# A change to a kernel

A Trainium2 kernel in raw Bass. Each change is traced through the code before it is run; then its result is given, and at the end why.

## The inputs

From the reference program:

~~~python
kernel_name = 'mk_xattn_seq_d4_seqx_r8_47b00c'
~~~

The reference program's inputs, by name, type and shape:

~~~text
x: float32 [16, 56, 256]
ctx_1024: float32 [16, 1500, 128]
pos_1xS: int32 [1, 56]
mask_BxS2_bk0: bool [16, 1500]
mask_BxS_ik0: int32 [16, 56]
L0_xattn_W_mem: float32 [256, 128]
L0_xattn_W_gate: float32 [256, 512]
L0_xattn_b_gate: float32 [256]
L0_xattn_norm_w: float32 [256]
L1_xattn_ln_q_g: float32 [256]
L1_xattn_ln_q_b: float32 [256]
L1_xattn_Wq: float32 [256, 1024]
L1_xattn_Wkv: float32 [128, 2048]
L1_xattn_Wo: float32 [1024, 256]
L1_xattn_attn_gate: float32 [1]
L1_xattn_ln_ff_g: float32 [256]
L1_xattn_ln_ff_b: float32 [256]
L1_xattn_W1: float32 [256, 1024]
L1_xattn_W2: float32 [1024, 256]
L1_xattn_ff_gate: float32 [1]
L2_xattn_ln_in_w: float32 [256]
L2_xattn_ln_post_attn_w: float32 [256]
L2_xattn_ln_post_cross_w: float32 [256]
L2_xattn_v_qkv: float32 [256, 768]
L2_xattn_l_qkv: float32 [256, 768]
L2_xattn_v_dense: float32 [256, 256]
L2_xattn_l_dense: float32 [256, 256]
L2_xattn_cq_w: float32 [256, 128]
L2_xattn_ckv_w: float32 [128, 256]
L2_xattn_cdense_w: float32 [128, 256]
L2_xattn_v_gate: float32 [256, 688]
L2_xattn_v_up: float32 [256, 688]
L2_xattn_v_down: float32 [688, 256]
L2_xattn_l_gate: float32 [256, 688]
L2_xattn_l_up: float32 [256, 688]
L2_xattn_l_down: float32 [688, 256]
L3_xattn_ln_q_g: float32 [256]
L3_xattn_ln_q_b: float32 [256]
L3_xattn_Wq: float32 [256, 1024]
L3_xattn_Wkv: float32 [128, 2048]
L3_xattn_Wo: float32 [1024, 256]
L3_xattn_attn_gate: float32 [1]
L3_xattn_ln_ff_g: float32 [256]
L3_xattn_ln_ff_b: float32 [256]
L3_xattn_W1: float32 [256, 1024]
L3_xattn_W2: float32 [1024, 256]
L3_xattn_ff_gate: float32 [1]
~~~

## The kernel

This version passes the check below. Parts that the changes do not touch are left out, as marked.

~~~python
import numpy as np
import concourse.bass as bass
from concourse import mybir
from concourse.alu_op_type import AluOpType as ALU
from contextlib import ExitStack
F32 = mybir.dt.float32
F32R = mybir.dt.float32r
BF16 = mybir.dt.bfloat16
U8 = mybir.dt.uint8
I32 = mybir.dt.int32
ACT = mybir.ActivationFunctionType
AX = mybir.AxisListType
B, S, D, C, KEYS = 16, 56, 256, 128, 1500
PAD = 64
NT = B * PAD // 128
HEADS = 16
HQ = HEADS * S
RT = HQ // 128
KP, KT = 125, 12
CH = 3
CHK = KEYS // CH
DH = 64
INNER = HEADS * DH
FF = 4 * D
HD2, CHD = 16, 8
II = 688
IT = [(i, min(128, II - i)) for i in range(0, II, 128)]
VECTORS = [f"L{l}_{n}" for l in (1, 3) for n in ("ln_q_g", "ln_q_b", "ln_ff_g", "ln_ff_b")] + [
    "L2_ln_in_w", "L2_ln_post_attn_w", "L2_ln_post_cross_w"]
BIG = 3.3895313892515355e38
# ... lines 31 to 38 stand in the diff
        self.sem, self.n = sem, 0
    def step(self, by=1):
        self.n += by
        return self.sem, self.n
class Passed:
    def __init__(self, e):
        self.e, self.most = e, {}
    def wait_ge(self, sem, value):
        if value > self.most.get(sem.name, 0):
            self.most[sem.name] = value
            self.e.wait_ge(sem, value)
# ... lines 50 to 58 left out
def tokens(arr, k, half):
    return arr[:, k, :].rearrange("p (b q) -> p b q", b=B)[:, HALF * half:HALF * half + HALF, 0:S]
def real(ap):
    return ap.rearrange("p (b q) -> p b q", q=S)
def build(nc, io, out):
    with ExitStack() as ctx:
        def sem(name):
            return ctx.enter_context(nc.semaphore(name))
        def sbuf(name, width, dt=F32, scope=ctx):
            return scope.enter_context(nc.sbuf_tensor(name, [128, width], dt))[:, :]
        psum = [ctx.enter_context(nc.psum_tensor(f"bank{i}", [128, 512], F32)) for i in range(8)]
# ... lines 70 to 77 stand in the diff
        vecs = sbuf("vectors", 2 * len(VECTORS))
        gates = sbuf("gates", 4)
        mv = sbuf("stats", NT * 6).rearrange("p (t s) -> p t s", t=NT)
        mean_var = sbuf("mean_var", NT * 2).rearrange("p (t s) -> p t s", t=NT)
        st = sbuf("row_stats", 8 * NT).rearrange("p (a t) -> p a t", t=NT)
        expert = sbuf("expert", 2 * NT).rearrange("p (a t) -> p a t", t=NT)
        rope = sbuf("rope", 2 * HD2)
        causal = sbuf("causal", S)
        head8 = sbuf("head8", HEADS)
        head16 = sbuf("head16", 8)
        mx = sbuf("row_max", 4 * 8).rearrange("p (a c) -> p a c", a=4)
        self_st = sbuf("self_stats", 2 * 3 * 16).rearrange("p (i k c) -> p i k c", i=2, k=3)
        dense = ExitStack()
        XT = sbuf("x_T", 4 * B * PAD, scope=dense).rearrange("p (k n) -> p k n", k=4)
        A = sbuf("area", 12 * B * PAD, scope=dense)
        W = sbuf("weights", 10240, scope=dense)
        small = sbuf("small", 640, scope=dense)
        dense.close()
# ... lines 96 to 107 stand in the diff
        def vec(name, k):
            c = 2 * VECTORS.index(name) + k
            return vecs[:, c:c + 1]
        def head_queries(half, h):
            return QO[:, HALF * half:HALF * half + HALF, S * h:S * h + S]
        l0_p_T = [A[:, i * 3072:(i + 1) * 3072].rearrange("p (k c) -> p k c", k=KT) for i in range(2)]
        l0_scores = [A[:, 6144 + i * KEYS:6144 + (i + 1) * KEYS] for i in range(2)]
        l0_zeros = A[:, 9144:9144 + KEYS]
        L0W = W[:, 8192:10240]
        w_mem = L0W[:, 0:2 * C].rearrange("p (k c) -> p k c", k=2)
# ... lines 118 to 121 left out
        x0T = XT[:, 0:2, :].rearrange("p k (b q) -> p k b q", b=B)
        kt0 = [QO_flat[:, i * KEYS:(i + 1) * KEYS] for i in range(4)]
        kn0 = [QO_flat[:, 4 * KEYS + i * KT * C:4 * KEYS + (i + 1) * KT * C] for i in range(4)]
        at0 = 4 * KEYS + 4 * KT * C
        q0T_flat = QO_flat[:, at0:at0 + B * PAD]
        q0T = q0T_flat.rearrange("p (b q) -> p b q", b=B)
        mcT = QO_flat[:, at0 + B * PAD:at0 + 2 * B * PAD]
        mc_nat = A[:, 0:2048].rearrange("p (t d) -> p t d", t=NT)
        fused = A[:, 2048:4096].rearrange("p (t d) -> p t d", t=NT)
        junk = A[:, 4096:4352]
        XN = A[:, 8192:12288].rearrange("p (k t d) -> p k t d", k=2, t=NT)
        g_wq, g_wkT = w3(0, 2, INNER), w3(2048, 8, C)
        g_wo, g_w1, g_w2 = w3(4096, 8, D), w3(6144, 2, FF), w3(8192, 8, D)
        qT = A[:, 0:8 * B * S].rearrange("p (j n) -> p j n", j=8)
        aoT = A[:, 0:8 * B * PAD].rearrange("p (j n) -> p j n", j=8)
# ... lines 137 to 141 left out
        wcq, wckT, wcv, wcd = w3(8960, 2, C), W[:, 9216:9344], value_w[:, 0:C], value_w[:, C:C + D]
# ... lines 143 to 155 left out
        cqT = A[:, 0:B * S]
        WM = A[:, 1024:3072].rearrange("p (h c) -> p h c", h=HEADS)
        CV_flat = A[:, 0:HEADS * (C + CHD)]
        CV = A[:, 0:HEADS * C].rearrange("p (h c) -> p h c", h=HEADS)
        cx_flat = A[:, 3072:3072 + B * PAD]
        cxT = cx_flat.rearrange("p (k n) -> p k n", k=1)
        HT = A.rearrange("p (x n) -> p x n", x=12)
        s_join = sem("s_join")
        s_w = {n: sem(f"s_w_{n}") for n in ("l0", "l0b", "l1a", "l1b", "l2q", "l2t", "l2a", "l2b", "l3a", "l3b")}
        s_const, s_out = sem("s_const"), sem("s_out")
        s_zeroed = sem("s_zeroed")
        s_made, s_emptied_act, s_emptied_dve = sem("s_made"), sem("s_emptied_act"), sem("s_emptied_dve")
        prod = Products(s_made, {"act": s_emptied_act, "dve": s_emptied_dve})
# ... lines 169 to 181 stand in the diff
        s_types = sem("s_types")
        s_flags, s_rope, s_rot, s_rot_sum = sem("s_flags"), sem("s_rope"), sem("s_rotated"), sem("s_rotated_sum")
        s_sq, s_ssc, s_s1, s_se = (sem(f"s_self_{n}") for n in ("q", "scores", "shifted", "exp"))
        s_s2, s_stp, s_scp, s_scx, s_sco = (
            sem(f"s_self_{n}") for n in ("normed", "transposed", "copied", "sums", "out"))
        s_ctx, s_wm, s_cv, s_silu = sem("s_ctx_split"), sem("s_wm"), sem("s_cv"), sem("s_silu")
        def join(e, on, n):
            e.drain().then_inc(s_join, 1)
            on.wait_ge(s_join, ENGINES * n)
# ... lines 191 to 196 left out
        class Norm:
            def __init__(self, kind, masked, first=None):
                self.kind, self.masked = kind, masked
                self.g = self.bias = None
                if first is None:
                    self.bn = [stat_steps.step() for _ in range(NT)] if kind == "layer" else None
                    self.stat = [stat_steps.step() for _ in range(NT)]
# ... lines 204 to 206 left out
                self.mask = [row_steps.step() for _ in range(2)] if masked else []
                self.rows = [[row_steps.step() for _ in range(NT)]]
                if masked:
                    self.rows.append([row_act_steps.step() for _ in range(NT)])
                self.parts = {}
            def transposes(self, who):
                for m in range(2 if self.masked else 1):
                    for h in range(2):
                        for k in range(2):
                            self.parts[m, h, k] = prod.take(who)
# ... lines 217 to 271 left out
        J = {"q0": 1, "l0": 2, "fused": 3, "l1q": 4, "l1": 5, "l1ff": 6, "flags": 7, "qkv": 8, "self": 9,
             "l2q": 10, "l2": 11, "l2post": 12, "mlp": 13, "l3q": 14, "l3": 15, "l3ff": 16}
# ... lines 274 to 286 left out
        def dve_rows(e, on, n):
            on.wait_ge(*n.stat[NT - 1])
            src, eps, scale = ((mean_var[:, :, 1], 1e-5, 1.0) if n.kind == "layer"
                               else (st[:, 3, :], 1e-6, 1.0 / D))
            e.tensor_scalar(st[:, 0, :], src, scale, eps, ALU.mult, ALU.add).then_inc(s_row, 1)
# ... lines 292 to 294 left out
            if n.masked:
                for m in range(2):
                    e.tensor_tensor(st[:, 4 + m, :], st[:, 2, :], expert[:, m, :], ALU.mult).then_inc(s_row, 1)
                on.wait_ge(*n.mask[0])
# ... lines 299 to 306 left out
        def dve_norm_out(e, on, n):
            for (m, h, k), i in n.parts.items():
                on.wait_ge(*prod.made[i])
                e.tensor_scalar(XT[:, 2 * m + k, 512 * h:512 * h + 512], bank(i)[:, :], vec(n.g, k), None,
                                ALU.mult).then_inc(s_emptied_dve, 1)
# ... lines 312 to 314 left out
        def act_masked_rows(e, on, n):
            on.wait_ge(*n.mask[1])
# ... lines 317 to 326 left out
        def dve_stats(e, on, n, t):
# ... lines 328 to 331 left out
            else:
                e.tensor_tensor_reduce(
                    out=XN[:, 1, t, :], in0=X[:, t, :], in1=X[:, t, :], scale=1.0, scalar=0.0,
                    op0=ALU.mult, op1=ALU.add, accum_out=st[:, 3, t:t + 1]).then_inc(s_stat, 1)
# ... lines 336 to 347 left out
        def empty(e, on, i, me, dst, src, scale):
# ... lines 349 to 351 left out
            if me == "act":
                e.activation(dst, src, ACT.Copy, scale=scale).then_inc(s_emptied_act, 1)
            else:
                e.tensor_scalar(dst, src, scale, None, ALU.mult).then_inc(s_emptied_dve, 1)
# ... lines 356 to 373 left out
        ctx_rows = io["ctx"].rearrange("b (p k) c -> b p (k c)", p=KP)
        def sp_l0_keysT(e, on):
            for b in range(B):
                if b >= 4:
                    on.wait_ge(s_sc, 3 * ((b - 4) // 2 + 1))
                e.dma_start(kt0[b % 4], io["ctxT"][b]).then_inc(s_l0_kt[b % 4], 16)
        def act_l0_keys(e, on, u):
            for b in (2 * u, 2 * u + 1):
                if u >= 2:
                    on.wait_ge(s_pv, u - 1)
                for lo, hi in ((0, 112), (112, KP)):
                    e.dma_start(kn0[b % 4][lo:hi, :], ctx_rows[b, lo:hi, :]).then_inc(s_l0_kn[b % 4], 16)
        def pe_l0(e, on):
            for s in range(L0U + 2):
# ... lines 388 to 396 left out
                if s >= 2:
# ... lines 398 to 400 left out
                    on.wait_ge(s_ov, u - 1)
# ... lines 402 to 409 left out
                    x.then_inc(s_pv, 1)
# ... lines 411 to 423 left out
        def l0_evacuate(e, on, u, c, done):
            on.wait_ge(s_tr, 3 * u + c + 1)
            on.wait_ge(s_pv, u - 1)
            dst = l0_p_T[u % 2][0:KP, 4 * c:4 * c + 4, 0:128]
            src = psum[3 + c][0:KP, :].rearrange("p (k r) -> p k r", k=4)
# ... lines 429 to 444 left out
        def dve_l0(e, on):
            for s in range(L0U + 2):
                if s < L0U:
                    for c in range(CH):
# ... lines 449 to 451 left out
                        e.tensor_tensor_reduce(
                            out=l0_scores[s % 2][:, c * CHK:(c + 1) * CHK], in0=psum[c][:, 0:CHK],
                            in1=l0_zeros[:, c * CHK:(c + 1) * CHK], scale=1.0, scalar=-BIG,
                            op0=ALU.add, op1=ALU.max, accum_out=mx[:, s % 2, c:c + 1]).then_inc(s_mx, 1)
# ... lines 456 to 458 left out
                if s >= 2:
                    u = s - 2
                    on.wait_ge(s_pv, u + 1)
                    e.tensor_copy(mcT[:, 128 * u:128 * u + 128], psum[6 + u % 2][:, 0:128]).then_inc(s_ov, 1)
                if s < L0U:
# ... lines 464 to 466 left out
                    e.tensor_scalar(l0_scores[s % 2], l0_scores[s % 2], mx[:, s % 2, 5:6], None,
                                    ALU.mult).then_inc(s_l0_norm, 1)
# ... lines 469 to 473 left out
        def sp_l0_gate(e, on):
            on.wait_ge(s_join, ENGINES * J["l0"])
            w = s_w["l0b"]
            e.dma_start(w_memT, io["W_memT"]).then_inc(w, 16)
            e.dma_start(w_gateT, io["W_gateT"].rearrange("(k p) n -> p k n", p=128)).then_inc(w, 16)
            e.dma_start(b_gate, io["b_gate"].to_broadcast([128, D])).then_inc(w, 16)
            e.dma_start(norm_w, io["norm_w"].to_broadcast([128, D])).then_inc(w, 16)
            e.dma_start(X, io["x"]).then_inc(w, 16)
            e.dma_start(vecs, io["vectors"]).then_inc(s_const, 16)
            e.dma_start(gates, io["gates"].to_broadcast([128, 4])).then_inc(s_const, 16)
# ... lines 484 to 501 left out
        def act_l0_gate(e, on):
# ... lines 503 to 506 left out
            for t, i in enumerate(gate_prod):
                on.wait_ge(*prod.emptied[i])
                e.activation(fused[:, t, :], fused[:, t, :], ACT.Sigmoid).then_inc(s_sig, 1)
            act_root(e, on, l0_var)
            join(e, on, J["fused"])
        def pool_l0_gate(e, on):
            on.wait_ge(s_w["l0b"], 80)
            for t in range(NT):
                on.wait_ge(*prod.emptied[mc_prod[t]])
                on.wait_ge(s_sig, t + 1)
                e.tensor_tensor(fused[:, t, :], fused[:, t, :], mc_nat[:, t, :], ALU.mult).then_inc(s_fuse, 1)
                on.wait_ge(s_fuse, 2 * t + 1)
                e.tensor_tensor(fused[:, t, :], fused[:, t, :], X[:, t, :], ALU.add).then_inc(s_fuse, 1)
            join(e, on, J["fused"])
        def dve_l0_gate(e, on):
# ... lines 522 to 524 left out
            def square_sums(t):
# ... lines 526 to 528 left out
                e.tensor_tensor_reduce(
                    out=junk, in0=fused[:, t, :], in1=fused[:, t, :], scale=1.0, scalar=0.0,
                    op0=ALU.mult, op1=ALU.add, accum_out=st[:, 3, t:t + 1]).then_inc(s_stat, 1)
            for t, i in enumerate(gate_prod):
                on.wait_ge(*prod.made[i])
                e.tensor_tensor(fused[:, t, :], bank(i)[:, 0:D], b_gate, ALU.add).then_inc(s_emptied_dve, 1)
# ... lines 535 to 538 left out
            e.tensor_scalar(st[:, 0, :], st[:, 3, :], 1.0 / D, 1e-6, ALU.mult, ALU.add).then_inc(s_row, 1)
# ... lines 540 to 542 left out
            for t in range(NT):
                e.scalar_tensor_tensor(X[:, t, :], fused[:, t, :], st[:, 2, t:t + 1], norm_w, ALU.mult,
                                       ALU.mult).then_inc(s_row, 1)
# ... lines 546 to 548 left out
        def sp_gated_a(e, on, l):
            w = s_w[f"l{l}a"]
            e.dma_start(g_wq, io[f"L{l}_Wq"].rearrange("(k p) n -> p k n", p=128)).then_inc(w, 16)
            e.dma_start(g_wkT, io[f"L{l}_WkT"].rearrange("(k p) n -> p k n", p=128)).then_inc(w, 16)
            e.dma_start(value_w, io[f"L{l}_Wkv"][:, INNER:2 * INNER]).then_inc(w, 16)
        def sp_gated_b(e, on, l):
            w = s_w[f"l{l}b"]
            e.dma_start(g_wo, io[f"L{l}_Wo"].rearrange("(k p) n -> p k n", p=128)).then_inc(w, 16)
            e.dma_start(g_w1, io[f"L{l}_W1"].rearrange("(k p) n -> p k n", p=128)).then_inc(w, 16)
            e.dma_start(g_w2, io[f"L{l}_W2"].rearrange("(k p) n -> p k n", p=128)).then_inc(w, 16)
# ... lines 559 to 600 left out
        class Cross:
            def __init__(self, n, masked):
                self.n, self.masked = n, masked
                self.u0, self.g0, self.b0 = n * U, n * G, n * B
                self.masks = sum(1 for x in (True, False, True)[:n] if x) * B
                self.zeros = sum(1 for x in (True, False, True)[:n] if not x)
            def scores(self, u, c):
                return s_sc, 3 * (L0U + self.u0 + u) + c + 1
# ... lines 609 to 618 left out
            def high(self, u, c):
                return s_eh, 3 * (self.u0 + u) + c + 1
            def low(self, u, c):
                return s_el, 3 * (self.u0 + u) + c + 1
            def spread(self, g):
                return s_sp, self.g0 + g + 1
            def inverse(self, g):
# ... lines 626 to 639 stand in the diff
                return s_mb, self.masks + self.zeros + (b if self.masked else 0) + 1
            def first(self, k):
                return s_fl, 7 * self.n + k + 1
            def first_high(self, k):
                return s_fh, 7 * self.n + k + 1
            def keysT(self, b, c):
                return s_kt, 2 * (self.n * (B - 1) * CH + (b - 1) * CH + c + 1)
            def keys(self, b, c):
                return s_kn, 2 * (self.n * (B - 1) * CH + (b - 1) * CH + c + 1)
            def q(self, g):
# ... lines 650 to 684 stand in the diff
                    on.wait_ge(*layers[x.n - 1].mask(B - 1))
                else:
                    on.wait_ge(*layers[0].mask(B - 1))
            keysT(0), keys(0), mask(0)
            keysT(1), mask(1), keys(1)
            for b in range(2, B):
                keysT(b), keys(b), mask(b)
# ... lines 692 to 698 stand in the diff
                    if u:
                        on.wait_ge(*x.maxima(u - 1, c))
                    cols = slice(c * CHK, (c + 1) * CHK)
                    for n, (i, j) in enumerate(((0, 0), (0, 1), (1, 0))):
                        m = e.matmul(psum[c][:, 0:CHK], QSs[i][g % 2][:, lo:lo + 128],
                                     KTs[j][b % 2][:, cols], start=(n == 0), stop=(n == 2))
# ... lines 705 to 720 stand in the diff
                on.wait_ge(*x.exp(u))
                for c in range(CH):
                    if u:
                        on.wait_ge(*x.low(u - 1, c))
                    for k in range(4):
                        m = e.transpose(psum[3 + c][0:KP, 128 * k:128 * k + 128],
                                        SB[u % 2][:, (4 * c + k) * KP:(4 * c + k + 1) * KP], ident)
                    m.then_inc(s_tr, 1)
            def spread(g):
                us = units_of(g)
                if g >= 2:
                    on.wait_ge(*x.o_out(g - 2))
                for i, u in enumerate(us):
                    on.wait_ge(*x.recip(u))
                    m = e.transpose(psum[6 + g % 2][:, 128 * i:128 * i + 128],
                                    mx[:, u % 4, 5:6].to_broadcast([128, 128]), ident)
                m.then_inc(s_sp, 1)
            for s in range(U + 3):
                if s < U:
                    scores(s)
                for g, part, of in work_of(s):
                    sums(g, part, of)
                if 1 <= s <= U:
                    transposes(s - 1)
                    if units_of(group_of(s - 1))[-1] == s - 1:
                        spread(group_of(s - 1))
        def act_cross(e, on, x):
            def first_high(k, dst, src, sem, value):
                on.wait_ge(sem, value)
# ... lines 750 to 767 stand in the diff
                        on.wait_ge(*x.transposed(u, c))
                        e.copy(PTs[0][g % 2][0:KP, 4 * c:4 * c + 4, lo:lo + 128],
                               psum[3 + c][0:KP, :].rearrange("p (k r) -> p k r", k=4)).then_inc(s_eh, 1)
                    if units_of(g)[-1] == u:
                        n = 128 * len(units_of(g))
                        on.wait_ge(*x.spread(g))
                        if g >= 2:
                            on.wait_ge(*x.o_out(g - 2))
                        e.copy(inverse[g % 2][:, 0:n], psum[6 + g % 2][:, 0:n]).then_inc(s_in, 1)
                if s < U:
                    on.wait_ge(*x.negmax(s))
                    e.activation(SB[s % 2], SB[s % 2], ACT.Exp, bias=mx[:, s % 4, 3:4],
                                 accum_out=mx[:, s % 4, 4:5]).then_inc(s_ex, 1)
        def dve_cross(e, on, x):
            def first_low(k, dst, src, high):
                on.wait_ge(*x.first_high(k))
# ... lines 784 to 796 stand in the diff
                on.wait_ge(*x.mask(b))
                if u >= 2:
                    on.wait_ge(*x.transposed(u - 2, 2))
                    on.wait_ge(*x.exp(u - 2))
                for c in range(CH):
                    on.wait_ge(*x.scores(u, c))
                    e.tensor_tensor_reduce(
                        out=SB[u % 2][:, c * CHK:(c + 1) * CHK], in0=psum[c][:, 0:CHK],
                        in1=mb[:, c * CHK:(c + 1) * CHK], scale=1.0, scalar=-BIG,
                        op0=ALU.add, op1=ALU.max, accum_out=mx[:, u % 4, c:c + 1]).then_inc(s_mx, 1)
                on.wait_ge(*x.maxima(u, 2))
                e.tensor_reduce(mx[:, u % 4, 3:4], mx[:, u % 4, 0:3], AX.X, ALU.max, negate=True).then_inc(s_nx, 1)
            def o_out(g):
# ... lines 810 to 825 stand in the diff
                u = s - 1
                if 0 <= u < U:
                    on.wait_ge(*x.exp(u))
                    if u >= 4:
                        on.wait_ge(*x.spread(group_of(u - 4)))
                    e.reciprocal(mx[:, u % 4, 5:6], mx[:, u % 4, 4:5]).then_inc(s_rc, 1)
                for g, part, of in work_of(s):
                    if part == of - 1:
# ... lines 834 to 844 stand in the diff
        def pool_cross(e, on, x):
            def cut(high, low, src, sem, value, moving=False):
                if moving:
                    e.tensor_copy(high, src).then_inc(sem, 1)
                else:
                    e.tensor_scalar(high, src, 1.0, 1.0, ALU.mult, ALU.mult).then_inc(sem, 1)
                on.wait_ge(sem, value - 1)
                e.tensor_tensor(low, src, high.bitcast(F32), ALU.subtract).then_inc(sem, 1)
            def keysT(b, c):
                cols = slice(c * CHK, (c + 1) * CHK)
# ... lines 855 to 867 stand in the diff
                if g >= 2:
                    on.wait_ge(*x.scores(units_of(g - 2)[-1], 2))
                cut(QSs[0][g % 2][:, 0:n], QSs[1][g % 2][:, 0:n], QO[:, g // NG, lo:lo + n], *x.q(g), moving=True)
            def mask(b):
                on.wait_ge(*x.mask_loaded(b))
                if b >= 2:
                    on.wait_ge(*x.maxima((b - 1) * RT - 1, 2))
                e.tensor_scalar(MB[b % 2], mask_raw, -1.0, BIG, ALU.add, ALU.mult).then_inc(s_mb, 1)
            if not x.masked:
                e.memset(MB[0], 0.0).then_inc(s_mb, 1)
            else:
# ... lines 879 to 891 stand in the diff
            wb = s_w[f"l{g.l}b"]
            for (j, half), i in g.value.items():
                bank_free(on, i)
                for hh in range(2):
                    h = 2 * j + hh
                    x = e.matmul(bank(i)[64 * hh:64 * hh + 64, 0:HALF * S], value_w[:, DH * h:DH * h + DH],
                                 head_queries(half, h), start=True, stop=True)
# ... lines 899 to 903 left out
            for t, i in enumerate(g.wo):
# ... lines 905 to 918 left out
            for t, i in enumerate(g.down):
# ... lines 920 to 943 left out
        def pool_zero_pads(e, k):
            e.memset(A.rearrange("p (x q) -> p x q", q=PAD)[:, 0:k * B, S:PAD], 0.0).then_inc(s_zeroed, 1)
# ... lines 946 to 949 left out
        def sp_experts(e, on):
            for m, n in enumerate("vl"):
                e.dma_start(wqkv[:, 2 * m:2 * m + 2, :],
                            io[f"L2_{n}_qkv"].rearrange("(k p) n -> p k n", p=128)).then_inc(s_w["l2q"], 16)
                e.dma_start(wden[:, 2 * m:2 * m + 2, :],
                            io[f"L2_{n}_dense"].rearrange("(k p) n -> p k n", p=128)).then_inc(s_w["l2q"], 16)
            e.dma_start(types, io["types"]).then_inc(s_types, 16)
            e.dma_start(pos[0:S, :], io["pos"].to_broadcast([S, S])).then_inc(s_types, 16)
            e.dma_start(table[0:S, :], io["rope"]).then_inc(s_types, 16)
            e.dma_start(tidx[0:S, :], io["index"]).then_inc(s_types, 16)
            e.dma_start(head16, io["head16"]).then_inc(s_types, 16)
            e.dma_start(head8, io["head8"]).then_inc(s_types, 16)
            e.dma_start(causal, io["causal"]).then_inc(s_types, 16)
        def sp_l2a(e, on):
            on.wait_ge(s_join, ENGINES * J["l1ff"])
            w = s_w["l2a"]
            e.dma_start(wcq, io["L2_cq_w"].rearrange("(k p) n -> p k n", p=128)).then_inc(w, 16)
            e.dma_start(wckT, io["L2_ckT"]).then_inc(w, 16)
            e.dma_start(wcv, io["L2_ckv_w"][:, C:2 * C]).then_inc(w, 16)
            e.dma_start(wcd, io["L2_cdense_w"]).then_inc(w, 16)
        def dve_flags(e, on):
# ... lines 971 to 973 left out
            e.tensor_tensor(expert[:, 0, :], st[:, 6, :], st[:, 7, :], ALU.mult).then_inc(s_flags, 1)
# ... lines 975 to 999 left out
        def pe_qkv(e, on):
            pe_transposes(e, on, in_norm)
            norm_out(on, in_norm)
            on.wait_ge(s_w["l2q"], 64)
# ... lines 1004 to 1034 left out
        def dve_qkv(e, on):
# ... lines 1036 to 1038 left out
            for t in range(NT):
# ... lines 1040 to 1044 left out
                e.tensor_tensor(rotA[t % 2].rearrange("p (h c) -> p h c", c=HD2), qk, cb, ALU.mult).then_inc(s_rot, 1)
# ... lines 1046 to 1053 left out
        def pool_qkv(e, on):
            for t in range(NT):
                on.wait_ge(s_rot, 2 * t + 2)
                on.wait_ge(*prod.emptied[qk_prod[t]])
                e.tensor_tensor(rotA[t % 2], rotA[t % 2], rotB[t % 2], ALU.add).then_inc(s_rot_sum, 1)
            join(e, on, J["qkv"])
        def pe_self(e, on):
            def scores(i):
                on.wait_ge(s_sq, 4 * i + 4)
                on.wait_ge(s_s1, 4 * (i - 2) + 2)
                for b in range(2):
                    for j in range(8):
                        x = e.matmul(
                            psum[6 * (i % 2) + b][:, 64 * j:64 * j + S],
                            QB[i % 2][:, b, j // 4, 2 * (j % 4):2 * (j % 4) + 2, :].rearrange("p h q -> p (h q)"),
                            QKT[:, 2 + j // 4, 128 * i + 64 * b:128 * i + 64 * b + S], start=True, stop=True)
                x.then_inc(s_ssc, 1)
# ... lines 1071 to 1077 left out
            def sums(i):
                on.wait_ge(s_scp, 2 * i + 2)
                on.wait_ge(s_sco, 2 * i)
                for b in range(2):
                    for h in range(HEADS):
                        x = e.matmul(psum[4 + b][64 * b:64 * b + 64, HD2 * h:HD2 * h + HD2],
                                     ST[64 * b:64 * b + S, h // 2, 64 * (h % 2):64 * (h % 2) + 64],
                                     V[64 * b:64 * b + S, i, HD2 * h:HD2 * h + HD2], start=True, stop=True)
                x.then_inc(s_scx, 1)
# ... lines 1087 to 1097 left out
        def pool_self(e, on):
            for i in range(NT):
                on.wait_ge(s_ssc, i - 1)
                for b in range(2):
                    for k in range(2):
                        e.tensor_tensor(
# ... lines 1104 to 1106 left out
                            ALU.mult).then_inc(s_sq, 1)
# ... lines 1108 to 1112 left out
        def dve_self(e, on):
            def shift(i):
# ... lines 1115 to 1117 left out
                for b in range(2):
                    e.tensor_tensor(
# ... lines 1120 to 1122 left out
                        ALU.add).then_inc(s_s1, 1)
# ... lines 1124 to 1127 left out
            def normalise(i):
                rows = SS[i % 2][:, :, :, 0:S]
                on.wait_ge(s_se, i + 1)
                e.tensor_reduce(self_stat(i, 1), rows, AX.X, ALU.add).then_inc(s_s2, 1)
# ... lines 1132 to 1134 left out
                e.tensor_tensor(rows, rows, self_spread(self_stat(i, 2)), ALU.mult).then_inc(s_s2, 1)
# ... lines 1136 to 1141 left out
        def act_self(e, on):
            def copies(i):
                on.wait_ge(s_stp, i + 1)
                on.wait_ge(s_scx, i)
                for n in range(2):
                    e.copy(ST[:, 4 * n:4 * n + 4, :],
                           psum[2 + n][:, :].rearrange("p (j r) -> p j r", j=4)).then_inc(s_scp, 1)
            def outputs(i):
                on.wait_ge(s_scx, i + 1)
                for b in range(2):
                    e.copy(CN[64 * b:64 * b + 64, i, :], psum[4 + b][64 * b:64 * b + 64, 0:D]).then_inc(s_sco, 1)
# ... lines 1153 to 1193 left out
        def dve_l2q(e, on):
            for m in range(2):
                for t in range(NT):
                    e.tensor_scalar(XN[:, m, t, :], CN[:, t, :], expert[:, m, t:t + 1], None,
                                    ALU.mult).then_inc(s_ctx, 1)
# ... lines 1199 to 1205 left out
            e.tensor_tensor(
                WM, wckT.rearrange("p (o c) -> p o c", o=1).to_broadcast([128, HEADS, C]),
                head8.rearrange("p (h o) -> p h o", o=1).to_broadcast([128, HEADS, C]), ALU.mult).then_inc(s_wm, 1)
# ... lines 1209 to 1221 left out
        def sp_l2b(e, on):
            on.wait_ge(s_join, ENGINES * J["l2"])
            w = s_w["l2b"]
            for m, x in enumerate("vl"):
                for n, name in enumerate(("gate", "up")):
                    at = 4 * m + 2 * n
                    e.dma_start(wgu[:, at:at + 2, :],
                                io[f"L2_{x}_{name}"].rearrange("(k p) n -> p k n", p=128)).then_inc(w, 16)
                e.dma_start(wdown[:, 6 * m:6 * m + 5, :],
                            io[f"L2_{x}_down"][0:640, :].rearrange("(k p) n -> p k n", p=128)).then_inc(w, 16)
                e.dma_start(wdown[0:II - 640, 6 * m + 5, :], io[f"L2_{x}_down"][640:II, :]).then_inc(w, 16)
# ... lines 1233 to 1270 left out
        def pe_mlp(e, on):
# ... lines 1272 to 1284 left out
            for t, i in enumerate(dn_prod):
                bank_free(on, i)
                last = len(IT) - 1
                for m in range(2):
                    for n, (_, rows) in enumerate(IT):
# ... lines 1290 to 1294 left out
        def act_mlp(e, on):
            for m in range(2):
                for n, (i0, rows) in enumerate(IT):
# ... lines 1298 to 1303 left out
        def dve_mlp(e, on):
            for m in range(2):
                for n, (i0, rows) in enumerate(IT):
                    for half in range(2):
# ... lines 1308 to 1311 left out
                        e.tensor_tensor(dst, real(bank(i)[0:rows, 0:HALF * S]), dst,
                                        ALU.mult).then_inc(s_emptied_dve, 1)
            dve_residual(e, on, dn_prod, None, g3.q_norm)
            join(e, on, J["mlp"])
        def sync(e):
            on = Passed(e)
            w = s_w["l0"]
            e.dma_start(w_mem, io["W_mem"].rearrange("(k p) c -> p k c", p=128)).then_inc(w, 16)
            e.dma_start(XT[:, 0:2, :], io["xT"]).then_inc(w, 16)
            e.dma_start(ident, io["ident"]).then_inc(w, 16)
# ... lines 1322 to 1328 stand in the diff
            sp_experts(e, on)
            sp_l2a(e, on)
            sp_cross(e, on, layers[1])
            sp_l2b(e, on)
            on.wait_ge(*prod.made[gu_prod["up", 1, len(IT) - 1, 1]])
            sp_gated_a(e, on, 3)
            sp_cross(e, on, layers[2])
            on.wait_ge(s_join, ENGINES * J["l3"])
            sp_gated_b(e, on, 3)
            on.wait_ge(s_join, ENGINES * J["l3ff"])
# ... lines 1339 to 1341 left out
        def tensor(e):
# ... lines 1343 to 1347 left out
            pe_cross(e, on, layers[0])
# ... lines 1349 to 1354 left out
            pe_cross(e, on, layers[1])
# ... lines 1356 to 1359 left out
            pe_cross(e, on, layers[2])
# ... lines 1361 to 1435 left out
def kernel(**inputs):
# ... lines 1437 to 1440 left out
    pad_T = np.zeros((D, B, PAD), np.float32)
    pad_T[:, :, :S] = g["x"].transpose(2, 0, 1)
    types = np.zeros((B, 2, PAD), np.int32)
# ... lines 1444 to 1448 left out
    part = np.arange(128)
    a = {
        "x": natural(g["x"]),
        "xT": np.ascontiguousarray(pad_T.reshape(2, 128, B * PAD).swapaxes(0, 1)),
        "ctx": g["ctx_1024"],
        "ctxT": np.ascontiguousarray(g["ctx_1024"][:, key_order].transpose(0, 2, 1)),
        "mask": np.ascontiguousarray(g["mask_BxS2_bk0"][:, key_order]),
# ... lines 1456 to 1460 left out
        "vectors": np.ascontiguousarray(np.concatenate(
            [g[n.replace("_", "_xattn_", 1)].reshape(2, 128).T for n in VECTORS], axis=1)),
# ... lines 1463 to 1467 left out
        "index": np.arange(S, dtype=np.float32).reshape(S, 1),
        "head16": ((part[:, None] // HD2 == np.arange(8)) * HD2 ** -0.5).astype(np.float32),
        "head8": (part[:, None] // CHD == np.arange(HEADS)).astype(np.float32),
        "causal": np.where(np.arange(S) <= part[:, None] % PAD, 0.0, -BIG).astype(np.float32),
        "L2_ckT": np.ascontiguousarray(g["L2_xattn_ckv_w"][:, :C].T),
    }
    for l in (1, 3):
        for n in ("Wq", "Wkv", "Wo", "W1", "W2"):
            a[f"L{l}_{n}"] = g[f"L{l}_xattn_{n}"]
        a[f"L{l}_WkT"] = np.ascontiguousarray(g[f"L{l}_xattn_Wkv"][:, :INNER].T)
# ... lines 1478 to 1484 stand in the diff
    build(nc, io, out)
    r = run_bass_kernel_spmd(nc, [{f"in_{n}": v for n, v in a.items()}], core_ids=[0])
    o = r.results[0]["out"]
    return np.ascontiguousarray(o.transpose(2, 0, 1, 3).reshape(B, S, D))
~~~

## The check

Each version is built for the chip and then run in the instruction-level simulator with its race detector on. The run must end, and the outputs must be finite and agree with the reference within bounds. A version can fail by a data race, a semaphore race, a deadlock, NaN or inf, wrong values, a read of memory that it has not written, or a refusal by the build. The simulator fills memory that was never written with NaN and refuses most reads of bytes that still belong to an earlier tile.

## Change 1, to the kernel above

~~~diff
--- before.py
+++ after.py
@@ -31,8 +31,10 @@
 HALF = B // 2
 L0U = B // 2
 U = B * RT
-NG = (RT + 1) // 2
+GROUPS = ((0, 2), (2, 2), (4, 3))
+NG = len(GROUPS)
 G = B * NG
+WIDE = 128 * max(n for _, n in GROUPS)
 ENGINES = 4
 class Steps:
     def __init__(self, sem):
@@ -70,8 +72,6 @@
         X = sbuf("x_nat", NT * D).rearrange("p (t d) -> p t d", t=NT)
         QO_flat = sbuf("q_and_o", B * HQ)
         QO = QO_flat.rearrange("p (b r) -> p b r", b=B)
-        kt_raw = sbuf("ctx_T", KEYS)
-        kn_raw = sbuf("ctx_nat", KT * C)
         mask_raw = sbuf("mask_bytes", KEYS, U8)
         value_w = sbuf("value_weights", INNER)
         ident = sbuf("ident", 128)
@@ -96,12 +96,17 @@
         att = ExitStack()
         def parts(name, width):
             return [[sbuf(f"{name}_{part}{i}", width, F32R, scope=att) for i in range(2)]
-                    for part in ("high", "low")]
-        KTs, KNs, QSs = parts("keys_T", KEYS), parts("keys_nat", KT * C), parts("q_stage", 256)
-        PTs = [[x.rearrange("p (k c) -> p k c", k=KT) for x in both] for both in parts("p_T", KT * 256)]
+                    for part in ("low", "high")][::-1]
+        staging = ExitStack()
+        kt_raw = [sbuf(f"ctx_T{i}", KEYS, scope=staging) for i in range(2)]
+        kn_at = [sbuf(f"at_keys_T_high{i}", KEYS, scope=staging) for i in range(2)]
+        kn_raw = [sbuf(f"ctx_nat{i}", KT * C, scope=staging) for i in range(2)]
+        staging.close()
+        KTs, KNs, QSs = parts("keys_T", KEYS), parts("keys_nat", KT * C), parts("q_stage", WIDE)
+        PTs = [[x.rearrange("p (k c) -> p k c", k=KT) for x in both] for both in parts("p_T", KT * WIDE)]
         SB = [sbuf(f"scores{i}", KEYS, scope=att) for i in range(2)]
         MB = [sbuf(f"mask{i}", KEYS, BF16, scope=att) for i in range(2)]
-        inverse = [sbuf(f"inverse{i}", 256, scope=att) for i in range(2)]
+        inverse = [sbuf(f"inverse{i}", WIDE, scope=att) for i in range(2)]
         att.close()
         def w3(lo, k, n):
             return W[:, lo:lo + k * n].rearrange("p (k n) -> p k n", k=k)
@@ -169,13 +174,15 @@
         s_l0_kt = [sem(f"s_l0_keysT{i}") for i in range(4)]
         s_l0_kn = [sem(f"s_l0_keys{i}") for i in range(4)]
         s_l0_norm, s_l0_ea, s_l0_ed = sem("s_l0_normed"), sem("s_l0_evac_act"), sem("s_l0_evac_dve")
-        s_ktl, s_knl, s_ml = sem("s_keysT_loaded"), sem("s_keys_loaded"), sem("s_mask_loaded")
+        s_ktl = [sem(f"s_keysT_loaded{i}") for i in range(2)]
+        s_knl = [sem(f"s_keys_loaded{i}") for i in range(2)]
+        s_ml = sem("s_mask_loaded")
         s_kt, s_kn, s_mb, s_q = sem("s_keysT_cut"), sem("s_keys_cut"), sem("s_mask"), sem("s_q_cut")
         s_fh, s_fl = sem("s_first_high"), sem("s_first_low")
         s_sc, s_mx, s_nx = sem("s_scores"), sem("s_max"), sem("s_negmax")
         s_ex, s_rc = sem("s_exp"), sem("s_recip")
         s_tr, s_eh, s_el = sem("s_transposed"), sem("s_high"), sem("s_low")
-        s_pv, s_os, s_ov = sem("s_sums"), sem("s_o_sum"), sem("s_o_out")
+        s_pv, s_ov = sem("s_sums"), sem("s_o_out")
         s_sp, s_in = sem("s_spread"), sem("s_inverse")
         s_gates, s_sig, s_fuse = sem("s_gates"), sem("s_sigmoid"), sem("s_fuse")
         s_stat, s_row, s_root, s_row_act = sem("s_stats"), sem("s_rows"), sem("s_root"), sem("s_rows_act")
@@ -626,14 +633,12 @@
                 return s_in, self.g0 + g + 1
             def sums(self, g):
                 return s_pv, L0U + self.g0 + g + 1
-            def o_sum(self, b, part):
-                return s_os, 2 * (self.b0 + b) + part + 1
             def o_out(self, g):
                 return s_ov, L0U + self.g0 + g + 1
             def keysT_loaded(self, b):
-                return s_ktl, 16 * (self.b0 + b + 1)
+                return s_ktl[b % 2], 16 * (self.b0 // 2 + b // 2 + 1)
             def keys_loaded(self, b):
-                return s_knl, 32 * (self.b0 + b + 1)
+                return s_knl[b % 2], 32 * (self.b0 // 2 + b // 2 + 1)
             def mask_loaded(self, b):
                 return s_ml, 16 * (self.masks + b + 1)
             def mask(self, b):
@@ -650,35 +655,34 @@
                 return s_q, 2 * (self.n * (G - 1) + g)
         layers = [Cross(0, True), Cross(1, False), Cross(2, True)]
         def units_of(g):
-            b, x = g // NG, g % NG
-            return [b * RT + j for j in (2 * x, 2 * x + 1) if j < RT]
+            first, n = GROUPS[g % NG]
+            return [g // NG * RT + first + j for j in range(n)]
         def group_of(u):
-            return u // RT * NG + (u % RT) // 2
+            return u // RT * NG + sum(1 for first, _ in GROUPS[1:] if u % RT >= first)
+        def column(u):
+            return 128 * (u - units_of(group_of(u))[0])
         def work_of(s):
-            for b in range(max(0, (s - 3) // RT - 1), B):
-                for g in range(b * NG, b * NG + NG):
-                    us = units_of(g)
-                    for n, u in enumerate(us):
-                        if u + 3 == s:
-                            yield g, n, len(us)
+            if 0 <= s - 3 < U:
+                us = units_of(group_of(s - 3))
+                yield group_of(s - 3), us.index(s - 3), len(us)
         FIRST_KT, FIRST_Q, FIRST_KN = (0, 2, 3), 1, (4, 5, 6)
         def sp_cross(e, on, x):
             def keysT(b):
-                if b:
-                    for c in range(CH):
-                        on.wait_ge(*(x.first(FIRST_KT[c]) if b == 1 else x.keysT(b - 1, c)))
-                e.dma_start(kt_raw, io["ctxT"][b]).then_inc(s_ktl, 16)
+                if b >= 2:
+                    on.wait_ge(*x.scores((b - 1) * RT - 1, 2))
+                e.dma_start(kt_raw[b % 2], io["ctxT"][b]).then_inc(s_ktl[b % 2], 16)
             def keys(b):
-                if b:
-                    on.wait_ge(*(x.first(FIRST_KN[2]) if b == 1 else x.keys(b - 1, 2)))
+                if b >= 2:
+                    on.wait_ge(*x.sums((b - 1) * NG - 1))
                 for lo, hi in ((0, 112), (112, KP)):
-                    e.dma_start(kn_raw[lo:hi, :], ctx_rows[b, lo:hi, :]).then_inc(s_knl, 16)
+                    e.dma_start(kn_raw[b % 2][lo:hi, :], ctx_rows[b, lo:hi, :]).then_inc(s_knl[b % 2], 16)
             def mask(b):
                 if x.masked:
                     if b:
                         on.wait_ge(*x.mask(b - 1))
                     e.dma_start(mask_raw, io["mask"][b:b + 1, :].to_broadcast([128, KEYS])).then_inc(s_ml, 16)
             if x.n:
+                on.wait_ge(s_join, ENGINES * J["l3q" if x.n == len(layers) - 1 else "l2q"])
                 on.wait_ge(*layers[x.n - 1].keysT(B - 1, 2))
                 on.wait_ge(*layers[x.n - 1].keys(B - 1, 2))
                 if layers[x.n - 1].masked:
@@ -692,7 +696,7 @@
         def pe_cross(e, on, x):
             def scores(u):
                 g, b = group_of(u), u // RT
-                lo = 128 * ((u % RT) % 2)
+                lo = column(u)
                 on.wait_ge(*(x.q(g) if g else x.first(FIRST_Q)))
                 for c in range(CH):
                     on.wait_ge(*(x.keysT(b, c) if b else x.first(FIRST_KT[c])))
@@ -705,16 +709,16 @@
                     m.then_inc(s_sc, 1)
             def sums(g, part, of):
                 us, b = units_of(g), g // NG
-                steps = ((0, 0), (0, 1), (1, 0)) if len(us) == 2 else ((0, 0), (1, 0))
+                cols_g = slice(0, 128 * len(us))
                 on.wait_ge(*x.inverse(g))
                 for k in range(KT * part // of, KT * (part + 1) // of):
                     cols = slice(k * C, (k + 1) * C)
                     on.wait_ge(*(x.keys(b, k // 4) if b else x.first(FIRST_KN[k // 4])))
                     on.wait_ge(*x.low(us[-1], k // 4))
-                    for n, (i, j) in enumerate(steps):
-                        m = e.matmul(psum[6 + g % 2][:, 0:256], KNs[i][b % 2][0:KP, cols],
-                                     PTs[j][g % 2][0:KP, k, :], start=(k == 0 and n == 0),
-                                     stop=(k == KT - 1 and n == len(steps) - 1))
+                    for n, (i, j) in enumerate(((0, 0), (0, 1), (1, 0))):
+                        m = e.matmul(psum[6 + g % 2][:, cols_g], KNs[i][b % 2][0:KP, cols],
+                                     PTs[j][g % 2][0:KP, k, cols_g], start=(k == 0 and n == 0),
+                                     stop=(k == KT - 1 and n == 2))
                 if part == of - 1:
                     m.then_inc(s_pv, 1)
             def transposes(u):
@@ -750,18 +754,19 @@
                 e.copy(dst, src).then_inc(s_fh, 1)
             def keysT(c):
                 cols = slice(c * CHK, (c + 1) * CHK)
-                first_high(FIRST_KT[c], KTs[0][0][:, cols], kt_raw[:, cols], *x.keysT_loaded(0))
+                first_high(FIRST_KT[c], KTs[0][0][:, cols], kt_raw[0][:, cols], *x.keysT_loaded(0))
             keysT(0)
-            e.copy(QSs[0][0], QO[:, 0, 0:256]).then_inc(s_fh, 1)
+            e.copy(QSs[0][0][:, 0:256], QO[:, 0, 0:256]).then_inc(s_fh, 1)
             keysT(1), keysT(2)
             for c in range(CH):
                 cols = slice(4 * c * C, 4 * (c + 1) * C)
-                first_high(FIRST_KN[c], KNs[0][0][0:KP, cols], kn_raw[0:KP, cols], *x.keys_loaded(0))
+                first_high(FIRST_KN[c], KNs[0][0][0:KP, cols], kn_raw[0][0:KP, cols],
+                           *x.keys_loaded(0))
             for s in range(U + 1):
                 u = s - 1
                 if u >= 0:
                     g = group_of(u)
-                    lo = 128 * ((u % RT) % 2)
+                    lo = column(u)
                     if g >= 2:
                         on.wait_ge(*x.sums(g - 2))
                     for c in range(CH):
@@ -784,13 +789,14 @@
                 e.tensor_tensor(dst, src, high.bitcast(F32), ALU.subtract).then_inc(s_fl, 1)
             def keysT(c):
                 cols = slice(c * CHK, (c + 1) * CHK)
-                first_low(FIRST_KT[c], KTs[1][0][:, cols], kt_raw[:, cols], KTs[0][0][:, cols])
+                first_low(FIRST_KT[c], KTs[1][0][:, cols], kt_raw[0][:, cols], KTs[0][0][:, cols])
             keysT(0)
-            first_low(FIRST_Q, QSs[1][0], QO[:, 0, 0:256], QSs[0][0])
+            first_low(FIRST_Q, QSs[1][0][:, 0:256], QO[:, 0, 0:256], QSs[0][0][:, 0:256])
             keysT(1), keysT(2)
             for c in range(CH):
                 cols = slice(4 * c * C, 4 * (c + 1) * C)
-                first_low(FIRST_KN[c], KNs[1][0][0:KP, cols], kn_raw[0:KP, cols], KNs[0][0][0:KP, cols])
+                first_low(FIRST_KN[c], KNs[1][0][0:KP, cols], kn_raw[0][0:KP, cols],
+                          KNs[0][0][0:KP, cols])
             def maxima(u):
                 b = u // RT
                 mb = MB[b % 2] if x.masked else MB[0]
@@ -810,16 +816,9 @@
                 us, b = units_of(g), g // NG
                 lo, n = 128 * (us[0] % RT), 128 * len(us)
                 acc = psum[6 + g % 2]
-                src = acc[:, 0:n]
                 on.wait_ge(*x.sums(g))
-                if len(us) == 1:
-                    src = inverse[g % 2][:, 128:256]
-                    e.tensor_copy(src, acc[:, 128:256]).then_inc(s_os, 1)
-                    on.wait_ge(*x.o_sum(b, 0))
-                    e.tensor_tensor(src, acc[:, 0:128], src, ALU.add).then_inc(s_os, 1)
-                    on.wait_ge(*x.o_sum(b, 1))
                 on.wait_ge(*x.inverse(g))
-                e.tensor_tensor(QO[:, b, lo:lo + n], src, inverse[g % 2][:, 0:n], ALU.mult).then_inc(s_ov, 1)
+                e.tensor_tensor(QO[:, b, lo:lo + n], acc[:, 0:n], inverse[g % 2][:, 0:n], ALU.mult).then_inc(s_ov, 1)
             for s in range(U + 3):
                 if s < U:
                     maxima(s)
@@ -834,11 +833,10 @@
                         o_out(g)
                 if 0 <= u < U:
                     g = group_of(u)
-                    lo = 128 * ((u % RT) % 2)
+                    lo = column(u)
                     for c in range(CH):
                         high = PTs[0][g % 2][0:KP, 4 * c:4 * c + 4, lo:lo + 128]
-                        low = (PTs[1][g % 2][0:KP, 4 * c:4 * c + 4, lo:lo + 128] if len(units_of(g)) == 2
-                               else PTs[0][g % 2][0:KP, 4 * c:4 * c + 4, 128:256])
+                        low = PTs[1][g % 2][0:KP, 4 * c:4 * c + 4, lo:lo + 128]
                         on.wait_ge(*x.high(u, c))
                         e.tensor_tensor(low, psum[3 + c][0:KP, :].rearrange("p (k r) -> p k r", k=4),
                                         high.bitcast(F32), ALU.subtract).then_inc(s_el, 1)
@@ -855,13 +853,15 @@
                 on.wait_ge(*x.keysT_loaded(b))
                 if b >= 2:
                     on.wait_ge(*x.scores((b - 1) * RT - 1, 2))
-                cut(KTs[0][b % 2][:, cols], KTs[1][b % 2][:, cols], kt_raw[:, cols], *x.keysT(b, c))
+                cut(KTs[0][b % 2][:, cols], KTs[1][b % 2][:, cols], kt_raw[b % 2][:, cols],
+                    *x.keysT(b, c))
             def keys(b, c):
                 cols = slice(4 * c * C, 4 * (c + 1) * C)
                 on.wait_ge(*x.keys_loaded(b))
                 if b >= 2:
                     on.wait_ge(*x.sums((b - 1) * NG - 1))
-                cut(KNs[0][b % 2][0:KP, cols], KNs[1][b % 2][0:KP, cols], kn_raw[0:KP, cols], *x.keys(b, c))
+                cut(KNs[0][b % 2][0:KP, cols], KNs[1][b % 2][0:KP, cols], kn_raw[b % 2][0:KP, cols],
+                    *x.keys(b, c))
             def q(g):
                 us = units_of(g)
                 lo, n = 128 * (us[0] % RT), 128 * len(us)
@@ -879,13 +879,13 @@
                 mask(0)
             for s in range(U):
                 b, j = s // RT, s % RT
-                if j % 2 == 0 and group_of(s) + 1 < G:
+                if column(s) == 0 and group_of(s) + 1 < G:
                     q(group_of(s) + 1)
                 if b + 1 < B:
-                    if j < CH:
-                        keysT(b + 1, j)
-                    elif j < 2 * CH:
-                        keys(b + 1, j - CH)
+                    if 0 < j <= CH:
+                        keysT(b + 1, j - 1)
+                    elif j > CH:
+                        keys(b + 1, j - CH - 1)
                     elif x.masked:
                         mask(b + 1)
         def pe_gated(e, on, g, after):
@@ -1322,7 +1322,7 @@
             sp_l0_keysT(e, on)
             sp_l0_gate(e, on)
             sp_gated_a(e, on, 1)
-            on.wait_ge(s_join, ENGINES * J["fused"])
+            on.wait_ge(s_join, ENGINES * J["l1q"])
             sp_cross(e, on, layers[0])
             on.wait_ge(s_join, ENGINES * J["l1"])
             sp_gated_b(e, on, 1)
@@ -1478,7 +1478,7 @@
     for n in ("v_qkv", "l_qkv", "v_dense", "l_dense", "cq_w", "ckv_w", "cdense_w", "v_gate", "v_up",
               "v_down", "l_gate", "l_up", "l_down"):
         a[f"L2_{n}"] = g[f"L2_xattn_{n}"]
-    nc = bacc.Bacc("TRN2", target_bir_lowering=False, num_devices=1)
+    nc = bacc.Bacc("TRN2", target_bir_lowering=False, num_devices=1, dynamic_dma_scratch_size=1024)
     io = {n: nc.dram_tensor(f"in_{n}", v.shape, mybir.dt.from_np(v.dtype), kind="ExternalInput").ap()
           for n, v in a.items()}
     out = nc.dram_tensor("out", (2, S, NT, D), F32, kind="ExternalOutput").ap()
~~~

### Trace

1. The hunks, in order.
- Constants: `GROUPS = ((0, 2), (2, 2), (4, 3))`, NG = 3 (was 4), G = 48, WIDE = 384.
- `kt_raw` and `kn_raw` leave the persistent area.
- `parts` allocates low before high. A `staging` stack holds two `kt_raw`, two fillers and two `kn_raw`. QSs, PTs and `inverse` grow to 384 columns a block.
- Semaphores: `s_ktl` and `s_knl` become pairs, and `s_os` goes.
- `Cross`: `o_sum` goes, and the loaded counts are per parity.
- `units_of`, `group_of`, `column` and `work_of` follow GROUPS. `sp_cross` has new waits.
- PE: `scores` uses `column`. `sums` covers 128 * len(us) columns of banks 6/7 with three products.
- ACT, DVE and Pool: new raw buffers and offsets, the single-unit path goes, and Pool's work moves by one unit.
- `sync` waits for `J["l1q"]` before layer 0. The DMA scratch becomes 1024.

2. Space, in bytes per partition. Persistent: X 8192, QO 57344, mask 1500, value_w 4096, ident 512, vectors 88, gates 16, mv 192, mean_var 64, st 256, expert 64, rope 128, causal 224, head8 64, head16 32, mx 128, self_st 384. The sum is 73284. Attention: KTs 24000, KNs 24576, QSs 6144, PTs 4 * 12 * 384 * 4 = 73728, SB 12000, MB 6000, inverse 3072. That is 149520, and the total is 222804. The Trainium skill's SBUF page gives 224 KiB = 229376 active, less the DMA scratch. With 1024 taken, about 228,200 remain, so a little over 5,000 are spare. The dense set (109056) is smaller than the attention set. No printed Pool code issues a DMA that would need the larger ring. This closes on the sum.

3. Where do the aliases fall? From the common base, staging puts the two `kt_raw` first, then two fillers of the same width, then the two `kn_raw`. `parts` puts the two KT low parts first, then the two KT high, then the two KN low, with the same widths in the same order. `[::-1]` then makes index 1 the low part. So each raw buffer is exactly its own low part. `e.tensor_tensor(low, src, high.bitcast(F32), ALU.subtract)` is in place at equal addresses, after the wait for `high`. On the first trip, DVE's in-place write waits for `x.first_high(k)`, which ACT's copy increments on completion. This closes.

4. Can a load overwrite live bytes? `kt_raw[0]` now lies over `XT`, and `kn_raw[0]` over `A`. Layer 0 loads only after `on.wait_ge(s_join, ENGINES * J["l1q"])`. Layers 1 and 2 wait for l2q and l3q. Each join drains the compute engines. For b = 2, `on.wait_ge(*x.scores((b - 1) * RT - 1, 2))` names unit 6, the last unit of batch 0, and `x.sums((b - 1) * NG - 1)` names group 2, its last group. Both protect the low parts.

5. Do the loaded counts agree? Layer 1, b = 0 needs 16 * (8 + 0 + 1) = 144 on `s_ktl[0]`. Layer 0 contributes eight loads = 128, and this load makes 144. `s_knl` has two DMAs per load, hence 32. The next load of a parity comes after the scores or sums that depended on the previous one. The counts are exact.

6. Does the removed single-unit path leave anything unordered? `o_out` waits for `x.sums(g)` and `x.inverse(g)`, then reads one PSUM operand, `acc[:, 0:n]`, and one SBUF operand. For n = 384 the accumulator is 1536 bytes, within a 2048-byte bank. The product order is legal, and `stop` is on n == 2. The operands close.

7. Pool on batch 0: at j = 0 it runs `q(1)` and `mask(1)`. j = 1..3 cuts keysT of batch 1, and j = 4..6 cuts keys 0..2. At s = 2, `column(2) == 0` gives `q(2)`, and at s = 4 it gives `q(3)`. For a middle batch, mask(b+1) sits on SP behind `keys(b+1)`, which waits for the last sums of batch b-1. The scores ahead of those sums need only queries cut before that Pool mask, so Pool's order alone adds no cycle.

8. PE order for the new groups. The loop issues `scores(s)`, then `sums(g, part, of)` for `work_of(s)`, then `transposes(s - 1)`, then `spread(group_of(s - 1))` when s - 1 ends its group. `work_of(s)` takes unit s - 3.
- Group 0, units 0 and 1: part 0 runs at s = 3. `transposes(1)` and `spread(0)` were issued at s = 2.
- Group 1, units 2 and 3: part 0 runs at s = 5. `transposes(3)` and `spread(1)` were issued at s = 4.
- Group 2, units 4, 5 and 6: part 0 runs at s = 7, since `us.index(4)` is 0 and `len(us)` is 3. `transposes(6)` and `spread(2)` also belong to s = 7, but follow the sums in the loop body.

9. Can `sums(2, 0, 3)` start before `spread(2)`? Its first line is `on.wait_ge(*x.inverse(g))`, with value g0 + g + 1 = 3 on `s_in` in layer 0. ACT's only printed increment is the `e.copy(inverse[g % 2][:, 0:n], ...)` line, once per group. Groups 0 and 1 give 2. The third copy is issued for u = 6, after `on.wait_ge(*x.spread(g))`, which needs `s_sp` = 3. Only PE's `spread(2)` gives that, and it is queued behind the blocked wait. ACT also needs `x.transposed(6, c)` first, that is, `transposes(6)`, likewise behind it.

10. Could another increment meet the value? `s_in` counts from `g0` with no L0U offset, so layer 0's target of 3 leaves no room for earlier increments. A second wait has the same shape: `on.wait_ge(*x.low(us[-1], k // 4))` with us[-1] = 6 asks for `s_el` = 19, while units 0 to 5 supply 18. DVE gives the 19th after `x.high(6, 0)`, which needs the transpose of unit 6. The two waits agree, so the cycle does not depend on a count read wrongly.

11. Could PE pass the wait? The waits are in PE's own program and `transposes(6)` follows them. The TensorE page of the Trainium skill allows only an LDWEIGHTS to be pulled ahead and says matmuls stay in program order. The transposes therefore cannot run first. In the old grouping a group had at most two units, so the three-step lag always put its last transpose one step before part 0.

12. Weighing. Space, aliases, joins, loaded counts and PSUM width close. The cycle in layer 0 at s = 7 runs PE sums → `s_in` → ACT copy → `s_sp` / `s_tr` → PE spread and transposes, queued after the sums. It holds on every schedule, and no earlier race turned up in the printed lines. The forecast is a hang in the first gated cross-attention layer, with a small doubt for the space margin.

Verdict before the run: it deadlocks (chance of passing: 2 in 100).

### Result

The version deadlocked.

~~~text
DeadlockException: Deadlock detected!
simulate(): machine quiescent with 11 timeline(s) still parked — deadlock:
  Core 0: PE waits for ACT, ACT waits for PE.
  Core 0: PE is stuck at I-6950 (EventSemaphore, just before kernel.py:719): s_inverse (Sem150) is 2 and must be >= 3. ACT I-2429 (TensorCopy, kernel.py:781) would add 1, but comes 4 instructions after I-2422, where ACT is stuck; 141 more instructions would add to it.
  Core 0: ACT is stuck at I-2422 (TensorCopy, kernel.py:774): s_transposed (Sem144) is 42 and must be >= 43. PE I-6967 (Matmult, kernel.py:730) would add 1, but comes 16 instructions after I-6950, where PE is stuck; 989 more instructions would add to it.
  Core 0: PL is stuck at I-520 (EventSemaphore, just before kernel.py:875): s_mask_loaded (Sem132) is 32 and must be >= 48. SP I-104 (DMACopy, kernel.py:683) would add 16, but comes 2 instructions after I-101, where SP is stuck; 29 more instructions would add to it.
  Core 0: DVE is stuck at I-24828 (TensorTensor, kernel.py:841): s_high (S
~~~

## Trying a fix

Steps 8 and 9 found it: `s_inverse` 2 of 3 is group 2's inverse, and `s_transposed` 42 of 43 is 24 from L0U plus 18, lacking unit 6. PE must issue `transposes(6)` and `spread(2)` before `sums(2, 0, 3)`; reordering needs no count or loop bound changed.

~~~diff
--- before.py
+++ after.py
@@ -743,10 +743,10 @@
                 if s < U:
                     scores(s)
-                for g, part, of in work_of(s):
-                    sums(g, part, of)
                 if 1 <= s <= U:
                     transposes(s - 1)
                     if units_of(group_of(s - 1))[-1] == s - 1:
                         spread(group_of(s - 1))
+                for g, part, of in work_of(s):
+                    sums(g, part, of)
         def act_cross(e, on, x):
             def first_high(k, dst, src, sem, value):
~~~

At s = 7 ACT can now make the inverse and DVE the low part of unit 6 while PE waits. `spread(g)` needs `o_out(g - 2)`, whose sums lie in an earlier step, so moving it forward closes no cycle. The last sums fall at s = 114, inside `range(U + 3)`. Pool cuts q(4) before it blocks on mask(2). The aliased raw buffers and the joins, hidden so far by the hang, are the remaining risk. Chance of passing: 84 in 100.

The patched version passed the check.

The run confirms that the reordered PE loop ends and passes the whole check, aliased raw buffers and joins included; the patched version was not run on a chip. The patch cures the fault and keeps the change. It also moves `transposes(s - 1)` ahead of that step's sums for the two-unit groups, which did not need it. By the code, a larger lag in `work_of`, with longer PE and DVE loops, would also serve.

## Why change 1 failed

An engine that issues in order must not wait for a result that depends, directly or through other engines, on an instruction later in its own queue. The rule comes from the code's per-engine order and the message. Before the change a group had at most two units, so the lag of three put its last transposes in an earlier step than part 0. The Trainium skill says matmuls stay in program order and lists unsatisfiable waits as a cause of hangs, so a chip would hang too (not run).

The trace in hindsight. Steps 8 and 9 decided it. Recomputed: the sum of 222804 bytes, 144 on `s_ktl[0]`, and 19 against 18 on `s_el`; all hold.

Step 11 is false in "always put its last transpose one step before part 0". The old one-unit group, unit 6, had its transpose at s = 7 and part 0 at s = 9, two steps before. The conclusion stands.

The failing version already built and ran, which settles the space doubt. The pass of the patched version bears out the aliases, joins and counts in the simulator.

To carry over. When a group in a software pipeline grows but its consumer's lag is keyed to the group's first member, check that whatever the in-order engine itself must issue for the last member stands before the consumer's first wait that depends on it, directly or through other engines.
